# A change to a kernel

A Trainium2 kernel in raw Bass. Each change is traced through the code before it is run; then its result is given, and at the end why.

## The inputs

From the reference program:

~~~python
kernel_name = 'mk_adaln_d1_jaxref_r8_d39bb7'
~~~

The reference program's inputs, by name, type and shape:

~~~text
L0_attn_x: float32 [4, 1024, 128]
L0_attn_w_qkv: float32 [384, 128]
L0_attn_w_proj: float32 [128, 128]
L0_attn_b_proj: float32 [128]
L0_ffn_g1: float32 [128]
L0_ffn_g2: float32 [128]
L0_ffn_wq: float32 [128, 1024]
L0_ffn_wk: float32 [128, 256]
L0_ffn_wv: float32 [128, 256]
L0_ffn_wo: float32 [1024, 128]
L0_ffn_router_w: float32 [128, 8]
L0_ffn_router_b: float32 [8]
L0_ffn_w1: float32 [8, 128, 256]
L0_ffn_w2: float32 [8, 128, 256]
L0_ffn_w3: float32 [8, 256, 128]
L0_c: float32 [4, 128]
L0_wmod: float32 [128, 768]
~~~

## The kernel

This version passes the check below. Parts that the changes do not touch are left out, as marked.

~~~python
from contextlib import ExitStack
import numpy as np
import concourse.bass as bass
from concourse import mybir
F32 = mybir.dt.float32
F16 = mybir.dt.float16
BF16 = mybir.dt.bfloat16
I32 = mybir.dt.int32
U32 = mybir.dt.uint32
ALU = mybir.AluOpType
ACT = mybir.ActivationFunctionType
AX = mybir.AxisListType
P = 128
B, S, D = 4, 1024, 128
NT = S // P
HKV, G, HD = 4, 4, 64
E, HID = 8, 256
TOPK = 2
CAP = B * S // 8
NTOK = B * S
NTT = NTOK // P
WQK = 2 * 2 * P + 2 * HD + HD
W_K = 4 * P
W_V = W_K + 2 * HD
SLOTS = 8
ETILES = 40
ROUNDS = ETILES // SLOTS
WE = 2 * HID + 2 * D
DW = D + 1
LN_EPS, RMS_EPS = 1e-5, 1e-6
A_SCALE = float(1.0 / np.sqrt(8.0).astype(np.float32))
NKV = B * HKV
OBANK = [range(0, 3), range(3, 6), range(6, 8)]
BLOCKS = [(j, i) for bank in OBANK for j in range(NT) for i in bank if i >= j]
SPH = len(BLOCKS) // 4
SPR = G * SPH
VW = 2 * HD + 2
def segments(c):
    out = []
    for at, (j, i) in enumerate(BLOCKS[4 * c:4 * c + 4]):
        if out and out[-1][0] == j and out[-1][1] + out[-1][2] == i:
            out[-1][2] += 1
        else:
            out.append([j, i, 1, at])
    return out
PIECES = [(i, h) for i in range(NT - 1, -1, -1) for h in range(i // 4 + 1)]
READER = {"max": "V", "row": "A", "k": "V", "v": "V", "q": "V", "r": "V", "turn": "A", "out": "V"}
def reader(entry):
    return READER[entry[0]]
PROJ = {6: ("k", 0), 7: ("k", 1), 8: ("q", 0, 0), 9: ("r", 0, 0), 10: ("q", 0, 1), 11: ("r", 0, 1), 12: ("v",),
        14: ("q", 1, 0), 15: ("r", 1, 0), 16: ("q", 1, 1), 17: ("r", 1, 1)}
OUTP = {18: ("turn", 0), 20: ("turn", 1), 22: ("turn", 2), 24: ("turn", 3), 25: ("out", 0), 34: ("out", 1)}
SUM_AT = {9: 0, 13: 1, 18: 2}
HIGH_AT = {11: 0, 15: 1, 20: 2}
LOW_AT = {12: 0, 17: 1, 21: 2}
def side_work(first, last):
    steps = []
    for s in range(SPR):
        h, c = divmod(s, SPH)
        now = []
        maxima = not (last and h == G - 1)
        if c < 6 and maxima:
            now += [("max", h, *PIECES[2 * c + n]) for n in range(2)]
        if not last and s in PROJ:
            now.append(PROJ[s])
        if not first and s in OUTP:
            now.append(OUTP[s])
        if c == 6 and maxima:
            now.append(("row", h))
        steps.append(now)
    return steps
PROLOGUE = [PROJ[s] for s in sorted(PROJ)] + [("max", G - 1, *p) for p in PIECES] + [("row", G - 1)]
EPILOGUE = [OUTP[s] for s in sorted(OUTP)]
def count(entries, eng=None):
    return sum(1 for e in entries if eng is None or reader(e) == eng)
HIGH_AFTER = {("r", 0, 0): 0, ("v",): 1, ("r", 1, 1): 2}
NORM_AFTER = {("k", 1): 2, ("r", 0, 0): 3, ("v",): 4, ("r", 1, 1): 5}
LOW_V = [s for s in range(SPR) if s % SPH in (1, 5, 7)]
def lows(it, s, eng):
    mine = [k for k in range(SPR) if (k in LOW_V) == (eng == "V")]
    return it * len(mine) + sum(1 for k in mine if k < s)
def flat(steps):
    return [e for st in steps for e in st]
def start(it, eng=None):
    if isinstance(it, int) and it == 0:
        return count(PROLOGUE, eng)
    if isinstance(it, int) and it == NKV:
        return start(NKV - 1, eng) + count(flat(side_work(False, True)), eng)
    return it * count(flat(side_work(False, False)), eng) + (count(PROLOGUE, eng) - count(EPILOGUE, eng))
SB = 3
assert all(count(w) % SB == 0 for w in (PROLOGUE, flat(side_work(True, False)), flat(side_work(False, False))))
class Steps:
    def __init__(self, widths):
        self.width = widths
        self.chunks = []
        self.first = []
        for s, w in enumerate(widths):
            self.first.append(len(self.chunks))
            for lo in range(0, w, 4):
                self.chunks.append((s, lo, min(4, w - lo)))
        self.first.append(len(self.chunks))
        self.n = len(widths)
        self.nchunks = len(self.chunks)
    def emptied(self, c, bank):
        return (c + 1 - bank) // 2
def build(nc, x, cT, wmod, w_qkvT, w_projT, b_proj, g1, g2, w_kv, w_o, router_w, router_b, w_exp, consts,
          cos_t, sin_t, out):
    ctx = ExitStack()
    with ctx:
        def sb(name, shape, dt=F32):
            return ctx.enter_context(nc.sbuf_tensor(name, shape, dt))
        def sem(name):
            return ctx.enter_context(nc.semaphore(name))
        rows_in = nc.dram_tensor("rows_in", [ETILES * P, DW], F32).ap()
        xnT_d = nc.dram_tensor("xnT_d", [B, P, 2, S], F16).ap()
        w_d = nc.dram_tensor("w_d", [HKV, P, 2, WQK], F16).ap()
        rows_out = nc.dram_tensor("rows_out", [NTOK + ETILES * P, D], F32).ap()
        psS = ctx.enter_context(nc.psum_tensor("psS", [P, 2, 1024], F32))
        psT = ctx.enter_context(nc.psum_tensor("psT", [P, 2, 512], F32))
        psO = ctx.enter_context(nc.psum_tensor("psO", [P, 2, 512], F32))
        score_banks = [psS[:, 0, 0:512], psS[:, 0, 512:1024]]
        out_banks = [psS[:, 1, 0:512], psS[:, 1, 512:1024], psO[:, 0, :]]
        side_banks = [psT[:, 0, :], psT[:, 1, :], psO[:, 1, :]]
        psTf = psT[:, :, :].rearrange("p a b -> p (a b)")
# ... lines 125 to 138 left out
        earlier = sb("earlier", [P, P], BF16)
# ... lines 140 to 153 left out
        def carve(words, restart=False):
            if restart:
                taken[0] = 0
            a = arena[:, taken[0]:taken[0] + words]
            taken[0] += words
            assert taken[0] <= 27 * S, taken[0]
            return a
        def tiles(a, n=D):
            return a.rearrange("p (j d) -> p j d", d=n)
# ... lines 163 to 177 left out
        def half16(words):
            return carve(words).bitcast(F16)
# ... lines 180 to 191 left out
        xs = half16(2 * S).rearrange("p (r a n) -> p r a n", r=2, a=2)
        att = carve(4 * S).rearrange("p (r j n) -> p r j n", r=2, j=NT)
        wexp_all = carve(SLOTS * WE, True).rearrange("p (k n) -> p k n", k=SLOTS)
        exp_xs = carve(SLOTS * DW)
# ... lines 196 to 201 left out
        NE = NTT * E
# ... lines 203 to 224 left out
        wo = sb("wo", [P, 2, 2 * D])
        vb = sb("vb", [P, 2, NT, VW], F16)
        pmax = sb("pmax", [P, 2, NT, 2])
        hmax = sb("hmax", [P, 2, NT])
        hrow = sb("hrow", [NT, 2, P], F16)
        oinv = sb("oinv", [P, NT])
        x1 = sb("x1", [P, B, NT, D])
        hres = sb("hres", [P, B, NT, D])
        wsplit = hres[:, :, :, :].rearrange("p b j d -> p (b j d)").bitcast(F16)[:, 0:2 * HKV * WQK].rearrange(
            "p (h a n) -> p h a n", h=HKV, a=2)
        expert = sb("expert", [P, B, NT])
        wy = sb("wy", [P, B, NT])
        wx = sb("wx", [P, B, NT])
        st4 = sb("st4", [P, B, 2, NT])
        rstd4 = sb("rstd4", [P, B, NT])
        sm1, sm2 = sb("sm1", [P, NTT]), sb("sm2", [P, NTT])
        row_sum16 = sb("row_sum16", [P, B * 16], BF16)
        carry = sb("carry", [P, B, 16])
        ohm16 = sb("ohm16", [P, NTT * E], BF16)
        ntile, tend, base = (sb(n, [P, E]) for n in ("ntile", "tend", "base"))
        past7, slotf = sb("past7", [P, ETILES]), sb("slotf", [P, NTT])
        back = sb("back", [P, SLOTS], U32)
        slot = sb("slot", [P, NTT], U32)
        texp = sb("texp", [1, ETILES], I32)
        late_in = sem("late_in")
        const_in, mod_e, mod_lhs, mod_mm, mod_cp, vec = (sem("const_in"), sem("mod_e"), sem("mod_lhs"),
                                                         sem("mod_mm"), sem("mod_cp"), sem("vec"))
        xnat_in, xrow_in = sem("xnat_in"), sem("xrow_in")
        n1_V, n1_P, n1_t, n1_T = sem("norm1_vec"), sem("norm1_pool"), sem("norm1_turned"), sem("norm1_T")
        n2_V, n2_P, n2_t, n2_T = sem("norm2_vec"), sem("norm2_pool"), sem("norm2_turned"), sem("norm2_T")
        a_qkv, a_qkv_cp = sem("a_qkv"), sem("a_qkv_cp")
        a_proj, a_proj_used = sem("a_proj"), sem("a_proj_used")
        wo_in, loads_in = [sem("wo_in0"), sem("wo_in1")], [sem("loads_in0"), sem("loads_in1")]
        xn_out, xn_hi, xn_lo = sem("xn_out"), sem("xn_high"), sem("xn_low")
        wraw_in, w_hi, w_lo, w_out = sem("wraw_in"), sem("w_high"), sem("w_low"), sem("w_out")
        waited = sem("waited")
        projected, wo_used = sem("projected"), sem("wo_used")
        side_full, side_V, side_A = sem("side_full"), sem("side_read_vec"), sem("side_read_act")
        r_sum, r_hi, r_lo, qk_in = sem("rotated"), sem("high_halves"), sem("low_halves"), sem("qk_in")
        max_ready, row_in = sem("max_ready"), sem("row_in")
        b_hi, lo_V, lo_P, b_read, v_hi = (sem("high_probs"), sem("low_probs_vec"), sem("low_probs_pool"),
                                          sem("outputs_read"), sem("high_values"))
        b_scores, b_exp, b_out, b_sum, b_norm, ones_set = (sem("b_scores"), sem("b_exp"), sem("b_out"), sem("b_sum"),
                                                           sem("b_norm"), sem("ones_set"))
        rt_var, rt_rstd, rt_ready, rt_t, rt_T, rt_mm, rt_d, rt_e, rt_sum, rt_cnt = (sem(n) for n in (
            "rt_var", "rt_rstd", "rt_ready", "rt_turned", "rt_T", "rt_logits", "rt_diff", "rt_exp", "rt_row_sums", "rt_counts"))
        vecc, veck, vecr = sem("vecc"), sem("veck"), sem("vecr")
        class Att:
            def __init__(self, n):
                self.S, self.M, self.E, self.T, self.TA, self.TV, self.PV = (sem(f"{n}_{w}") for w in (
                    "scores", "max", "exp", "turned", "turned_act", "turned_vec", "pv"))
        attA = Att("a")
        a_onorm, rsum_ready, plan, final = sem("a_onorm"), sem("rsum_ready"), sem("plan"), sem("final")
        e_z, e_oh, e_rank, e_slot = sem("e_z"), sem("e_one_hot"), sem("e_ranks"), sem("e_slot")
        scat = sem("scat")
        weighted, fin_P = sem("weighted"), sem("fin_pool")
        slot_in = [sem(f"slot_in{k}") for k in range(SLOTS)]
        m_xT, m_xTc, m_ab, m_a, m_u, m_h, m_y, m_yc = (sem(n) for n in (
            "m_xT", "m_xTc", "m_ab", "m_a", "m_u", "m_h", "m_y", "m_yc"))
        m_out = [sem(f"m_out{k}") for k in range(SLOTS)]
        gath = [sem(f"gathered{b}") for b in range(B)]
        fin, out_done, zero_in, fill_ready = sem("fin"), sem("out_done"), sem("zero_in"), sem("fill_ready")
        stepsA = Steps([NT] * NT)
        N1V, N1P, N2V, N2P = 6, 4, 9, 9
        NCONST, NLATE = 3, 9
        block = ctx.enter_context(nc.Block())
        def bc_mod(b, k):
            return mod[:, b, k * D:(k + 1) * D].unsqueeze(1).to_broadcast([P, NT, D])
        def bc_tok(stat):
            return stat.unsqueeze(2).to_broadcast([P, NT, D])
        def bc_row(v):
            return v.unsqueeze(1).to_broadcast([P, NT, D])
        def m_w(k):
            return wexp_all[:, k, :]
        def m_xs(k):
            return exp_xs[:, k * DW:k * DW + D]
        def psE(k):
            return psS[:, k // 2, (k % 2) * 512:(k % 2) * 512 + 512]
        @block.sync
        def _(sp):
            def load_nat(b):
                sp.dma_start(x_nat[:, :, :], x[b].rearrange("(j p) e -> p j e", p=P)).then_inc(xnat_in, 16)
            def load_row(b):
                sp.dma_start(x_row, x[b].rearrange("(p j) e -> p j e", p=P)).then_inc(xrow_in, 16)
# ... lines 309 to 322 left out
            def load_round(it, p):
                sp.dma_start(xs[:, p, :, :], xnT_d[it // HKV]).then_inc(loads_in[p], 16)
                sp.dma_start(wkv[:, p, :, :], w_d[it % HKV]).then_inc(loads_in[p], 16)
            def load_wo(it, p):
                sp.dma_start(wo[:, p, :], w_o[it % HKV]).then_inc(wo_in[p], 16)
            def spread_qk(n, p):
                def move(dst, src):
                    sp.dma_start(dst, src).then_inc(qk_in, 16)
# ... lines 331 to 340 left out
            def spread_q_low(n, p):
                sp.wait_ge(r_lo, 3 * n + 3)
                for h in range(2):
                    sp.dma_start(qA[0:HD, p, h::2, :], qlo[HD * h:HD * h + HD, :, :]).then_inc(qk_in, 16)
            def spread_row(read, p, g):
                sp.wait_ge(side_A, read)
                sp.dma_start(qB[HD:HD + 1, p, g, :].rearrange("o (i t) -> o i t", t=P),
                             hrow[:, g % 2, :]).then_inc(row_in, 16)
# ... lines 349 to 353 left out
            for b in range(B):
# ... lines 355 to 357 left out
                if b < B - 1:
                    sp.wait_ge(n2_P, N2P * b + 2)
                    load_row(b + 1)
                else:
                    sp.wait_ge(w_out, 16)
                    sp.wait_ge(xn_out, 16 * (B - 2))
# ... lines 364 to 375 left out
            def round_loads(it, p, first, last, ahead):
# ... lines 377 to 380 left out
                def row_of(h):
                    return start(it, "A") + work.index(("row", h)) + 1
                spread_row(row_of(0), p, 1)
                spread_row(row_of(1), p, 2)
                if not last:
                    spread_qk(it + 1, 1 - p)
                spread_row(row_of(2), p, 3)
                if not last:
                    spread_q_low(it + 1, 1 - p)
                    spread_row(row_of(3), 1 - p, 0)
                if not first and not last:
                    sp.wait_ge(wo_used, it)
                    load_wo(it + 1, 1 - p)
            round_loads(0, 0, True, False, True)
            with sp.Fori(1, NKV - 3, 2) as it:
                round_loads(it, 1, False, False, True)
                round_loads(it + 1, 0, False, False, True)
            round_loads(NKV - 3, 1, False, False, True)
            round_loads(NKV - 2, 0, False, False, False)
            round_loads(NKV - 1, 1, False, True, False)
            sp.wait_ge(e_slot, 1)
            sp.wait_ge(scat, 16 * NTT)
            def load_tile(k, u):
                e = sp.value_load(texp[0:1, bass.ds(u, 1)], min_val=0, max_val=E - 1)
                sp.dma_start(m_w(k), w_exp[bass.ds(e, 1)].rearrange("o p n -> (o p) n")).then_inc(slot_in[k], 16)
                sp.dma_start(exp_xs[:, k * DW:(k + 1) * DW], rows_in[bass.ds(u * P, P), :]).then_inc(slot_in[k], 16)
# ... lines 407 to 416 left out
            for b in range(B):
                if b < 2:
                    sp.wait_ge(fin_P, b + 1)
                else:
                    sp.wait_ge(fin, b - 1)
                sp.dma_start(out[b].rearrange("(p j) e -> p j e", p=P), yg[b]).then_inc(out_done, 16)
            sp.wait_ge(out_done, 16 * B)
        @block.gpsimd
        def _(pool):
# ... lines 426 to 433 left out
            def power(dst, st):
                return pool.tensor_tensor(dst[:, :], st[:, 3, :], mhalf, ALU.pow)
            def norm1(c, part):
                if part == 0:
                    pool.wait_ge(n1_V, N1V * c + 3)
                    pool.tensor_tensor(sq1, n1, n1, ALU.mult).then_inc(n1_P, 1)
                elif part == 1:
                    pool.wait_ge(n1_V, N1V * c + 5)
                    power(rstd1, st1).then_inc(n1_P, 1)
                else:
                    pool.wait_ge(n1_V, N1V * c + 6)
                    pool.tensor_tensor(n1, n1, bc_mod(c, 1), ALU.mult).then_inc(n1_P, 1)
                    pool.wait_ge(n1_P, N1P * c + 3)
                    pool.tensor_tensor(n1, n1, bc_mod(c, 0), ALU.add).then_inc(n1_P, 1)
            def norm2(c, part):
                xb, hb = x1[:, c, :, :], hres[:, c, :, :]
                if part == 0:
# ... lines 451 to 454 left out
                    pool.tensor_tensor(xb, xb, x_row, ALU.add).then_inc(n2_P, 1)
                elif part == 1:
                    pool.wait_ge(n2_V, N2V * c + 3)
                    pool.tensor_tensor(sq2, n2, n2, ALU.mult).then_inc(n2_P, 1)
                elif part == 2:
                    pool.wait_ge(n2_V, N2V * c + 5)
                    power(rstd2, st2).then_inc(n2_P, 1)
                elif part == 3:
                    pool.wait_ge(n2_V, N2V * c + 6)
                    pool.tensor_tensor(n2, n2, bc_mod(c, 4), ALU.mult).then_inc(n2_P, 1)
# ... lines 465 to 467 left out
                    pool.tensor_tensor(sq2, hb, hb, ALU.mult).then_inc(n2_P, 1)
                elif part == 4:
                    pool.wait_ge(n2_V, N2V * c + 8)
                    power(rstd2, st2).then_inc(n2_P, 1)
                else:
                    pool.wait_ge(n2_V, N2V * c + 9)
                    pool.tensor_tensor(n2, n2, bc_row(gb1[:, :]), ALU.mult).then_inc(n2_P, 1)
            def norms(b, first, last):
                for which, part in ((2, 0), (1, 0), (2, 1), (1, 1), (2, 2), (1, 2), (2, 3), (2, 4), (2, 5)):
                    if which == 1 and not last:
                        norm1(b + 1, part)
                    if which == 2 and not first:
                        norm2(b - 1, part)
                    if (which, part) == (1, 0) and b >= 2:
                        input2_low(b - 2)
            def input2_low(c):
                pool.wait_ge(xn_hi, c + 1)
                pool.tensor_tensor(xhl[:, 1, :], xn, xhl[:, 0, :], ALU.subtract).then_inc(xn_lo, 1)
# ... lines 486 to 497 left out
            def rotated(c, n, base, p):
                rows = HD if c == 0 else P
                t = (0, 1, 0)[c]
                last = max(VEC_AT[e] for e in PROJ_V if (e[0] == "k" if c == 0 else e[0] in "qr" and e[1] == c - 1))
                pool.wait_ge(side_V, base + last + 1)
                pool.tensor_tensor(rp1[0:rows, t, :], rp1[0:rows, t, :], rp2[0:rows, t, :], ALU.add).then_inc(r_sum, 1)
            def low_half(c, n, p):
                t = (0, 1, 0)[c]
                pool.wait_ge(r_hi, 3 * n + c + 1)
                if c == 0:
                    pool.tensor_tensor(kC[0:HD, p, :], rp1[0:HD, t, :], kB[0:HD, p, :], ALU.subtract).then_inc(r_lo, 1)
                else:
                    pool.tensor_tensor(qlo[:, c - 1, :], rp1[:, t, :], qhi[:, c - 1, :], ALU.subtract).then_inc(r_lo, 1)
            PROJ_V = [e for e in PROJ.values() if e[0] in "kqr"]
            VEC_AT = {e: i for i, e in enumerate(x for x in PROLOGUE if reader(x) == "V")}
# ... lines 513 to 529 left out
            def pool_round(it, p, first, last):
                VEC_AT.clear()
                VEC_AT.update({e: i for i, e in enumerate(x for x in flat(side_work(first, last)) if reader(x) == "V")})
                for s in range(SPR):
                    if s not in LOW_V:
                        pool.wait_ge(b_hi, it * SPR + s + 1)
                        pool.tensor_tensor(pl[:, s % 4, :], pf[:, s % 4, :], ph[:, s % 4, :], ALU.subtract).then_inc(lo_P, 1)
                    if not last:
                        if s in SUM_AT:
                            rotated(SUM_AT[s], it + 1, start(it, "V"), 1 - p)
                        if s in LOW_AT:
                            low_half(LOW_AT[s], it + 1, 1 - p)
            pool_round(0, 0, True, False)
            with pool.Fori(1, NKV - 1, 2) as it:
                pool_round(it, 1, False, False)
                pool_round(it + 1, 0, False, False)
            pool_round(NKV - 1, 1, False, True)
            pool.wait_ge(rt_var, 1)
            for b in range(B):
# ... lines 549 to 565 left out
        def _(act):
            def attend(s, a, it, scale):
                def turned(st_, c):
                    sx, lo, n = s.chunks[c]
                    act.wait_ge(a.T, it * s.nchunks + c + 1)
                    act.activation(probT[:, sx % 3, lo * P:(lo + n) * P], psT[:, 0, 0:n * P], ACT.Copy).then_inc(a.TA, 1)
                done = 0
                for k in range(s.n + 2):
                    if k < s.n:
                        act.wait_ge(a.M, it * s.n + k + 1)
                        w = s.width[k] * P
                        act.activation(prob[:, k % 3, 0:w], psS[:, k % 2, 0:w], ACT.Exp,
                                       bias=(nmax if scale == 1.0 else nmaxs)[:, k % 4:k % 4 + 1], scale=scale,
                                       accum_out=sums[:, k:k + 1]).then_inc(a.E, 1)
                    if k >= 2:
# ... lines 581 to 585 left out
            def qkv_in(b):
                act.wait_ge(n1_t, b + 1)
                act.activation(hT, psS[:, 0, :], ACT.Copy).then_inc(n1_T, 1)
                act.wait_ge(a_qkv, 3 * b + 1)
                act.activation(qT, psS[:, 1, :], ACT.Copy).then_inc(a_qkv_cp, 1)
                act.wait_ge(a_qkv, 3 * b + 2)
                act.activation(kT, psS[:, 0, :], ACT.Copy).then_inc(a_qkv_cp, 1)
                act.wait_ge(a_qkv, 3 * b + 3)
                act.activation(va.rearrange("p j d -> p (j d)"), psTf, ACT.Copy).then_inc(a_qkv_cp, 1)
            def input2(c, stored, bank=psO[:, :, :].rearrange("d a n -> d (a n)")):
                act.wait_ge(n2_t, c + 1)
                if stored:
                    act.wait_ge(xn_out, 16 * c)
                    act.wait_ge(xn_lo, c)
                act.activation(xn.rearrange("d (p j) -> d j p", j=NT),
                               bank.rearrange("d (j p) -> d j p", p=P),
                               ACT.Copy).then_inc(n2_T, 1)
                act.wait_ge(n2_T, c + 1)
                act.activation(xhl[:, 0, :], xn, ACT.Copy).then_inc(xn_hi, 1)
            act.wait_ge(wraw_in, 16)
            act.activation(wsplit[:, :, 0, :], wraw, ACT.Copy).then_inc(w_hi, 1)
            qkv_in(0)
            attend(stepsA, attA, 0, A_SCALE)
            qkv_in(1)
            for b in range(1, B - 1):
                attend(stepsA, attA, b, A_SCALE)
                qkv_in(b + 1)
                input2(b - 1, b > 1)
            attend(stepsA, attA, B - 1, A_SCALE)
            input2(B - 2, True)
            input2(B - 1, True, psS[:, 0, :])
            def read(e, bank, full, p):
                act.wait_ge(side_full, full)
                src = side_banks[bank]
                if e[0] == "turn":
                    c, h = divmod(e[1], 2)
                    ins = act.activation(aT[:, c, h * 512:(h + 1) * 512], src, ACT.Copy)
                else:
                    g = (e[1] + 1) % 2
                    ins = act.activation(hrow[:, g, :], src[0:NT, 0:P], ACT.Copy)
                ins.then_inc(side_A, 1)
            p0 = list(PROLOGUE)
            for i, e in enumerate(p0):
                if reader(e) == "A":
                    read(e, i % SB, i + 1, 0)
            def high_probs(it, s):
                act.wait_ge(b_exp, it * SPR + s + 1)
                act.activation(ph[:, s % 4, :], pf[:, s % 4, :], ACT.Copy).then_inc(b_hi, 1)
            def act_round(it, p, first, last):
                steps = side_work(first, last)
                i = 0
                for s in range(SPR):
                    act.wait_ge(b_scores, it * SPR + s + 1)
                    act.activation(pf[:, s % 4, :], score_banks[s % 2], ACT.Exp).then_inc(b_exp, 1)
                    if s > 0:
                        high_probs(it, s - 1)
                    elif not first:
                        high_probs(it - 1, SPR - 1)
                    for e in steps[s]:
                        if reader(e) == "A":
                            read(e, i % SB, start(it) + i + 1, 1 - p)
                        i += 1
            act.wait_ge(xn_out, 16 * B)
            act_round(0, 0, True, False)
            with act.Fori(1, NKV - 1, 2) as it:
                act_round(it, 1, False, False)
                act_round(it + 1, 0, False, False)
            act_round(NKV - 1, 1, False, True)
            high_probs(NKV - 1, SPR - 1)
            for i, e in enumerate(EPILOGUE):
                if reader(e) == "A":
                    read(e, i % SB, start(NKV) + i + 1, 0)
            for b in range(B):
                act.wait_ge(rt_t, b + 1)
                if b >= 2:
                    act.wait_ge(rt_mm, b - 1)
                act.activation(hfT[:, b % 2, :], psS[:, b % 2, :], ACT.Copy).then_inc(rt_T, 1)
            act.wait_ge(rt_d, 1)
            act.activation(sm2[:, :], sm1[:, :], ACT.Exp).then_inc(rt_e, 1)
            with act.Fori(0, ROUNDS) as rr:
                for k in range(SLOTS):
                    act.wait_ge(m_u, rr * SLOTS + k + 1)
                    act.activation(m_hv[:, k % 4, :], m_uv[:, k % 4, :], ACT.Gelu).then_inc(m_h, 1)
        @block.tensor
        def _(pe):
            def attend(s, a, it, scores, values):
                def turn(k):
                    pe.wait_ge(a.E, it * s.n + k + 1)
                    for c in range(s.first[k], s.first[k + 1]):
                        _, lo, n = s.chunks[c]
                        if c >= 2:
                            half = s.emptied(c, c % 2)
                            cnt = s.emptied(s.nchunks, c % 2)
                            pe.wait_ge((a.TA, a.TV)[c % 2], it * cnt + half)
                        for j in range(n):
                            last = pe.transpose(psT[:, c % 2, j * P:(j + 1) * P],
                                                prob[:, k % 3, (lo + j) * P:(lo + j + 1) * P], ident)
                        last.then_inc(a.T, 1)
                def pv(k):
                    cl = s.first[k + 1]
                    for q in range(2):
                        cnt = s.emptied(s.nchunks, q)
                        n = s.emptied(cl, q)
                        if n:
                            pe.wait_ge((a.TA, a.TV)[q], it * cnt + n)
                    values(k)
                for k in range(s.n + 3):
                    if k < s.n:
                        if k >= 2:
# ... lines 695 to 709 left out
            def qkv_of(b):
# ... lines 711 to 722 left out
                mm.then_inc(a_qkv, 1)
            def turn_input2(c, used, bank=None):
                pe.wait_ge(a_proj_used, used)
                pe.wait_ge(n2_P, N2P * (c + 1))
                for j in range(NT):
                    dst = psO[:, j // 4, (j % 4) * P:(j % 4 + 1) * P] if bank is None else bank[:, j * P:(j + 1) * P]
                    last = pe.transpose(dst, n2[:, j, :], ident)
                last.then_inc(n2_t, 1)
                pe.wait_ge(n2_T, c + 1)
            def attention(b):
                pe.wait_ge(a_qkv_cp, 3 * b + 3)
                def scoresA(i):
                    for h in range(2):
                        mm = pe.matmul(psS[:, i % 2, h * 512:(h + 1) * 512], qT[:, i * P:(i + 1) * P],
                                       kT[:, h * 512:(h + 1) * 512], start=True, stop=True)
                    return mm
                def projA(i):
                    pe.wait_ge(a_onorm, b * NT + i + 1)
                    pe.matmul(psO[:, i % 2, 256:256 + D], Oj[:, i % 2, :], wproj[:, :], start=True, stop=True).then_inc(a_proj, 1)
                def valuesA(i):
                    if i >= 2:
                        pe.wait_ge(a_proj_used, b * NT + i - 1)
                    for j in range(NT):
                        mm = pe.matmul(psO[:, i % 2, 0:D], probT[:, i % 3, j * P:(j + 1) * P], va[:, j, :],
                                       start=(j == 0), stop=(j == NT - 1))
                    mm.then_inc(attA.PV, 1)
                    if i >= 1:
                        projA(i - 1)
# ... lines 751 to 761 left out
            turn_input2(B - 2, NT * B)
            def fill(e, bank, p, n):
                dst = side_banks[bank]
                kind = e[0]
                if kind in "kqrv":
# ... lines 767 to 775 left out
                    h = e[-1]
                    w0 = W_K if kind == "k" else (2 * e[1] + (kind == "r")) * P
                    for k, (c, a) in enumerate(halves):
                        mm = pe.matmul(dst, wkv[:, p, c, w0:w0 + P], xs[:, p, a, h * 512:(h + 1) * 512],
                                       start=(k == 0), stop=(k == 2))
                    return mm
                if kind == "max":
                    g, i, h = (e[1] + 1) % G, e[2], e[3]
                    if g == 0 and (i, h) == PIECES[0]:
                        pe.wait_ge(qk_in, 144 * n + 144)
                    w = min(4, i + 1 - 4 * h) * P
                    diag = h == i // 4
                    mm = pe.matmul(dst[:, 0:w], qA[:, p, g, i * P:(i + 1) * P], kC[:, p, h * 512:h * 512 + w],
                                   start=True, stop=not diag)
                    if diag:
                        mm = pe.matmul(dst[:, w - P:w], identh[:, :], maskh[:, :], start=False, stop=True)
# ... lines 792 to 796 left out
                if kind == "turn":
                    c, h = divmod(e[1], 2)
                    for i in range(4):
                        mm = pe.transpose(dst[:, i * P:(i + 1) * P], att[:, p, 4 * h + i, c * P:(c + 1) * P], ident)
                    return mm
                for j in range(4):
# ... lines 803 to 807 left out
            def before(entries, i, base):
                if i < SB:
                    for eng, sm in (("V", side_V), ("A", side_A)):
                        if not (isinstance(base[eng], int) and base[eng] == 0):
                            pe.wait_ge(sm, base[eng])
                    return
                eng = reader(entries[i - SB])
                pe.wait_ge({"V": side_V, "A": side_A}[eng], base[eng] + count(entries[:i - SB + 1], eng))
            def side(entries, i, base, p, it):
                e = entries[i]
                before(entries, i, base)
                bank = i % SB
                nxt = e[0] in ("k", "q", "r", "v") or (e[0] in ("max", "row") and e[1] == G - 1)
                prev = e[0] in ("turn", "out")
                if prev:
# ... lines 823 to 825 left out
                    if e == ("out", 0):
                        k = entries.index(("turn", 3))
                        for eng, sm in (("V", side_V), ("A", side_A)):
                            pe.wait_ge(sm, base[eng] + count(entries[:k + 1], eng))
                mm = fill(e, bank, (1 - p) if (nxt or prev) else p, it + 1 if nxt else it)
                mm.then_inc(side_full, 1)
                if e == ("r", 1, 1):
# ... lines 833 to 837 left out
            def scoresB(it, p, s):
                g, c = divmod(s, SPH)
                if c == 0:
                    pe.wait_ge(row_in, 16 * (it * G + g) + 16)
# ... lines 842 to 850 left out
            def values_parts(it, p, s):
                g, c = divmod(s, SPH)
                def part(lo, hi):
                    for n in range(lo, hi):
# ... lines 855 to 859 left out
                        if first and not (isinstance(it, int) and it == 0 and g == 0):
                            pe.wait_ge(b_read, 3 * (it * G + g) - 2 + bank)
                        dst = out_banks[bank][:, (i % 3) * VW:(i % 3 + 1) * VW]
                        pe.matmul(dst, ph[:, s % 4, n * P:(n + 1) * P], vb[:, p, j, :],
# ... lines 864 to 866 left out
                        if last:
                            mm.then_inc(b_out, 1)
                def first_part():
                    eng = "V" if s in LOW_V else "P"
                    pe.wait_ge({"V": lo_V, "P": lo_P}[eng], lows(it, s, eng) + 1)
                    part(0, 2)
# ... lines 873 to 913 left out
            def turn_rows(b):
                pe.wait_ge(rt_ready, b + 1)
                if b >= 2:
                    pe.wait_ge(rt_T, b - 1)
                for j in range(NT):
                    last = pe.transpose(psS[:, b % 2, j * P:(j + 1) * P], hf[:, b, j, 0:D], ident)
                last.then_inc(rt_t, 1)
# ... lines 921 to 954 left out
            def second(t, k, reused):
                pe.wait_ge(m_h, t + 1)
                if reused:
                    pe.wait_ge(m_yc, t - 1)
                for c in range(2):
                    mm = pe.matmul(psO[:, k % 2, 0:P], m_hv[:, k % 4, c * P:(c + 1) * P],
                                   m_w(k)[:, 2 * HID + c * D:2 * HID + (c + 1) * D], start=(c == 0), stop=(c == 1))
                mm.then_inc(m_y, 1)
# ... lines 963 to 975 left out
        def _(v):
            class Chain:
                def __init__(self, s, start, per):
                    self.s, self.start, self.n, self.per = s, start, 0, per
                def __call__(self, ins):
                    self.n += 1
                    ins.then_inc(self.s, 1)
                    v.wait_ge(self.s, self.start + self.n)
                def end(self):
                    assert self.n == self.per, (self.n, self.per)
# ... lines 986 to 1003 left out
            def centred(n, per, c, src, dst, st, part):
                at = per * c
                if part == 0:
                    v.tensor_reduce(st[:, 0, :], src, AX.X, ALU.add).then_inc(n, 1)
                    v.wait_ge(n, at + 1)
                    v.tensor_scalar(st[:, 1, :], st[:, 0, :], -1.0 / D, None, ALU.mult).then_inc(n, 1)
                else:
                    v.wait_ge(n, at + 2)
                    v.tensor_tensor(dst, src, bc_tok(st[:, 1, :]), ALU.add).then_inc(n, 1)
            def variance(n, at, sq, st, eps):
                v.tensor_reduce(st[:, 2, :], sq, AX.X, ALU.add).then_inc(n, 1)
                v.wait_ge(n, at + 1)
                v.tensor_scalar(st[:, 3, :], st[:, 2, :], 1.0 / D, eps, ALU.mult, ALU.add).then_inc(n, 1)
            def norm1(c, part):
                if part < 2:
                    if part == 0:
                        v.wait_ge(xnat_in, 16 * c + 16)
                    centred(n1_V, N1V, c, x_nat, n1, st1, part)
                elif part == 2:
                    v.wait_ge(n1_P, N1P * c + 1)
                    variance(n1_V, N1V * c + 3, sq1, st1, LN_EPS)
                else:
                    v.wait_ge(n1_P, N1P * c + 2)
                    v.tensor_tensor(n1, n1, bc_tok(rstd1[:, :]), ALU.mult).then_inc(n1_V, 1)
            def norm2(c, part):
                if part < 2:
                    if part == 0:
                        v.wait_ge(n2_P, N2P * c + 2)
                    centred(n2_V, N2V, c, x1[:, c, :, :], n2, st2, part)
                elif part == 2:
                    v.wait_ge(n2_P, N2P * c + 3)
                    variance(n2_V, N2V * c + 3, sq2, st2, LN_EPS)
                elif part == 3:
                    v.wait_ge(n2_P, N2P * c + 4)
                    v.tensor_tensor(n2, n2, bc_tok(rstd2[:, :]), ALU.mult).then_inc(n2_V, 1)
                elif part == 4:
                    v.wait_ge(n2_P, N2P * c + 7)
                    variance(n2_V, N2V * c + 6, sq2, st2, RMS_EPS)
                else:
                    v.wait_ge(n2_P, N2P * c + 8)
                    v.tensor_tensor(n2, hres[:, c, :, :], bc_tok(rstd2[:, :]), ALU.mult).then_inc(n2_V, 1)
            NORM_AT = {0: (1, 0), 1: (1, 1), 2: (2, 0), 3: (2, 1), 4: (1, 2), 5: (2, 2), 6: (1, 3), 7: (2, 3)}
            def attention(b, first, last):
                def normA(k):
# ... lines 1048 to 1057 left out
                    which, part = NORM_AT.get(k, (0, 0))
                    if which == 1 and not last:
                        norm1(b + 1, part)
                    if which == 2 and not first:
                        norm2(b - 1, part)
                attend(stepsA, attA, b, A_SCALE, normA)
                normA(NT + 2)
                normA(NT + 3)
                if not first:
                    norm2(b - 1, 4)
                    norm2(b - 1, 5)
            NVEC = 11
# ... lines 1070 to 1116 left out
            v.wait_ge(ones_set, 4)
            def read(e, bank, full, p, it, own):
                v.wait_ge(side_full, full)
                src = side_banks[bank]
                kind = e[0]
                if kind == "k":
                    h = slice(e[1] * 512, (e[1] + 1) * 512)
                    v.tensor_tensor(rp1[0:HD, 0, h], src[0:HD, :], cosb[0:HD, 1, h], ALU.mult)
                    ins = v.tensor_tensor(rp2[0:HD, 0, h], src[HD:P, :], sinb[HD:P, 1, h], ALU.mult)
                elif kind == "v":
                    both = src.rearrange("p (j d) -> p j d", d=HD)
                    v.tensor_copy(vb[:, p, :, 0:HD], both).then_inc(v_hi, 1)
                    v.wait_ge(v_hi, it + 1)
                    ins = v.tensor_tensor(vb[:, p, :, HD + 2:VW], both, vb[:, p, :, 0:HD], ALU.subtract)
                elif kind in "qr":
                    h = slice(e[2] * 512, (e[2] + 1) * 512)
                    dst, tab = (rp1, cosb) if kind == "q" else (rp2, sinb)
                    if e == ("q", 1, 0):
                        v.wait_ge(r_lo, 3 * it + 1)
                    ins = v.tensor_tensor(dst[:, 1 - e[1], h], src, tab[:, 0, h], ALU.mult)
                elif kind == "max":
                    g, i, h = (e[1] + 1) % G, e[2], e[3]
                    w = min(4, i + 1 - 4 * h) * P
                    ins = v.tensor_reduce(pmax[:, g % 2, i, h:h + 1], src[:, 0:w], AX.X, ALU.max)
                else:
                    row = (it // HKV if not isinstance(it, int) else it // HKV)
                    dst = hres[:, row, 4 * e[1]:4 * e[1] + 4, :].rearrange("p j d -> p (j d)")
                    ins = v.tensor_tensor(dst, dst, src, ALU.add)
                ins.then_inc(side_V, 1)
                if kind == "max" and (e[2], e[3]) == PIECES[-1]:
                    g = (e[1] + 1) % G
                    v.wait_ge(side_V, own + 1)
                    v.tensor_reduce(hmax[:, g % 2, :], pmax[:, g % 2, :, :], AX.X, ALU.max, negate=True).then_inc(max_ready, 1)
            def norm(it, p, g, bank, part):
                n = 3 * (it * G + g) + bank
                m = len(OBANK[bank])
                at = slice(3 * bank, 3 * bank + m)
                o = out_banks[bank][:, 0:m * VW].rearrange("p (i d) -> p i d", d=VW)
                dst = att[:, p, at, g * HD:(g + 1) * HD]
                if part == 0:
                    v.wait_ge(b_out, n + 1)
                    v.reciprocal(oinv[:, at], o[:, :, HD]).then_inc(b_sum, 1)
                    v.tensor_copy(dst, o[:, :, HD + 2:VW]).then_inc(b_sum, 1)
                elif part == 1:
                    v.wait_ge(b_sum, 2 * n + 2)
                    v.tensor_tensor(dst, dst, o[:, :, 0:HD], ALU.add).then_inc(b_read, 1)
                else:
                    v.wait_ge(b_read, n + 1)
                    v.tensor_tensor(dst, dst, oinv[:, at].unsqueeze(2).to_broadcast([P, m, HD]), ALU.mult).then_inc(b_norm, 1)
            def low_probs(it, s):
                v.wait_ge(b_hi, it * SPR + s + 1)
                v.tensor_tensor(pl[:, s % 4, :], pf[:, s % 4, :], ph[:, s % 4, :], ALU.subtract).then_inc(lo_V, 1)
            def high_half(c, n, p):
                v.wait_ge(r_sum, 3 * n + c + 1)
                t = (0, 1, 0)[c]
                if c == 0:
                    v.tensor_copy(kB[0:HD, p, :], rp1[0:HD, t, :]).then_inc(r_hi, 1)
                else:
                    v.tensor_copy(qhi[:, c - 1, :], rp1[:, t, :]).then_inc(r_hi, 1)
            own = 0
            for i, e in enumerate(PROLOGUE):
                if reader(e) == "V":
                    read(e, i % SB, i + 1, 0, 0, own)
                    own += 1
                if e in HIGH_AFTER:
                    high_half(HIGH_AFTER[e], 0, 0)
                if e in NORM_AFTER:
                    norm2(B - 1, NORM_AFTER[e])
            def vec_round(it, p, first, last):
                steps = side_work(first, last)
                i, own = 0, 0
                for s in range(SPR):
                    h, c = divmod(s, SPH)
                    between = []
                    if s >= 1 and s - 1 in LOW_V:
                        between.append(lambda s=s: low_probs(it, s - 1))
                    if s == 0 and not first and SPR - 1 in LOW_V:
                        between.append(lambda: low_probs(it - 1, SPR - 1))
                    if c >= 6:
                        between.append(lambda h=h, c=c: norm(it, p, h, 0, c % 3))
                    elif h > 0:
                        between.append(lambda h=h, c=c: norm(it, p, h - 1, 1 + c // 3, c % 3))
                    elif not first:
                        between.append(lambda c=c: norm(it - 1, 1 - p, G - 1, 1 + c // 3, c % 3))
                    if s in HIGH_AT and not last:
                        between.append(lambda s=s: high_half(HIGH_AT[s], it + 1, 1 - p))
                    for e in steps[s]:
                        if reader(e) == "V":
                            n = it - 1 if e[0] == "out" else it + 1
                            read(e, i % SB, start(it) + i + 1, 1 - p, n, start(it, "V") + own)
                            own += 1
# ... lines 1208 to 1212 left out
            vec_round(0, 0, True, False)
            with v.Fori(1, NKV - 1, 2) as it:
                vec_round(it, 1, False, False)
                vec_round(it + 1, 0, False, False)
            vec_round(NKV - 1, 1, False, True)
            for bank in (1, 2):
                for part in range(3):
                    norm(NKV - 1, 1, G - 1, bank, part)
            own = 0
            for i, e in enumerate(EPILOGUE):
                if reader(e) == "V":
                    read(e, i % SB, start(NKV) + i + 1, 0, NKV - 1, start(NKV, "V") + own)
                    own += 1
            v.wait_ge(side_V, start(NKV, "V") + count(EPILOGUE, "V"))
            ch = Chain(vecc, 0, 73)
            for b in range(B):
# ... lines 1229 to 1260 left out
            for b in range(B):
                if b == 0:
                    ch(v.memset(carry[:, 0, :], 0.0))
                else:
                    ch(v.tensor_tensor(carry[:, b, :], carry[:, b - 1, :], psO[:, 1, (b - 1) * 16:b * 16], ALU.add))
            ch(v.tensor_tensor(start_c, carry[:, :, :], psO[:, 0, 0:B * 16].rearrange("p (b a) -> p b a", b=B), ALU.add))
            for j in range(NT):
                ch(v.tensor_tensor(cntb[:, :, j, :], start_c if j == 0 else cntb[:, :, j - 1, :], ohb[:, :, j, :], ALU.add))
            ch(v.tensor_tensor(cnt[:, :, 1, :], cnt[:, :, 1, :], cnt[:, :, 0, :], ALU.add))
            ch(v.scalar_tensor_tensor(em.rearrange("p n k e -> p (n k e)"), cnt.rearrange("p n k e -> p (n k e)"), float(CAP),
# ... lines 1271 to 1312 left out
            def rows(k, stored):
                v.tensor_copy(m_xTs[:, k % 4, :], psT[:, k % 2, 0:P]).then_inc(m_xTc, 1)
                k %= SLOTS
                if stored is not None:
                    v.wait_ge(m_out[k], 16 * stored)
                v.tensor_copy(back[:, k:k + 1], exp_xs[:, k * DW + D:(k + 1) * DW])
            def outputs(t, k):
                v.wait_ge(m_y, t + 1)
                v.tensor_copy(m_yv[:, k, :], psO[:, k % 2, 0:P]).then_inc(m_yc, 1)
            def step(rr, k, ahead, behind):
                t = rr * SLOTS + k
                v.wait_ge(m_ab, t + 1)
                v.tensor_copy(m_av[:, k % 4, :], psE(k % 4)[:, 0:HID]).then_inc(m_a, 1)
                if ahead:
                    v.wait_ge(m_xT, t + 3)
                    rows(k + 2, rr + (k + 2) // SLOTS if behind or k + 2 >= SLOTS else None)
                v.wait_ge(m_a, t + 1)
                v.tensor_tensor(m_uv[:, k % 4, :], psE(k % 4)[:, HID:2 * HID], m_av[:, k % 4, :], ALU.mult).then_inc(m_u, 1)
                if behind or k >= 3:
                    outputs(t - 3, (k - 3) % SLOTS)
# ... lines 1333 to 1344 left out
            for b in range(B):
# ... lines 1346 to 1349 left out
                if b < 2:
                    ins.then_inc(weighted, 1)
                else:
                    ch(ins)
                    v.tensor_tensor(yg[b], yg[b], hres[:, b, :, :], ALU.add).then_inc(fin, 1)
            ch.end()
def kernel(**inputs):
# ... lines 1357 to 1359 left out
    def row(a):
        return np.ascontiguousarray(a.reshape(-1))
    half = HD // 2
    turned = np.concatenate([np.arange(half, HD), np.arange(half)])
    def heads(w, hs, rot):
        cols = np.concatenate([h * HD + (turned if rot else np.arange(HD)) for h in hs])
        return w[:, cols]
# ... lines 1367 to 1380 left out
    cos, sin = (np.tile(f(ticks), (1, 4)).T for f in (np.cos, np.sin))
# ... lines 1382 to 1406 left out
    args = {k: nc.dram_tensor(k + "_dram", v.shape, mybir.dt.from_np(v.dtype), kind="ExternalInput").ap()
            for k, v in arrays.items()}
    out = nc.dram_tensor("out_dram", (B, S, D), F32, kind="ExternalOutput").ap()
# ... lines 1410 to 1413 left out
~~~

## The check

Each version is built for the chip and then run in the instruction-level simulator with its race detector on. The run must end, and the outputs must be finite and agree with the reference within bounds. A version can fail by a data race, a semaphore race, a deadlock, NaN or inf, wrong values, a read of memory that it has not written, or a refusal by the build. The simulator fills memory that was never written with NaN and refuses most reads of bytes that still belong to an earlier tile.

## Change 1, to the kernel above

~~~diff
--- before.py
+++ after.py
@@ -51,8 +51,8 @@
         14: ("q", 1, 0), 15: ("r", 1, 0), 16: ("q", 1, 1), 17: ("r", 1, 1)}
 OUTP = {18: ("turn", 0), 20: ("turn", 1), 22: ("turn", 2), 24: ("turn", 3), 25: ("out", 0), 34: ("out", 1)}
 SUM_AT = {9: 0, 13: 1, 18: 2}
-HIGH_AT = {11: 0, 15: 1, 20: 2}
-LOW_AT = {12: 0, 17: 1, 21: 2}
+HIGH_AT = {11: 0, 15: 1, 21: 2}
+LOW_AT = {12: 0, 17: 1, 22: 2}
 def side_work(first, last):
     steps = []
     for s in range(SPR):
@@ -262,6 +262,7 @@
         side_full, side_V, side_A = sem("side_full"), sem("side_read_vec"), sem("side_read_act")
         r_sum, r_hi, r_lo, qk_in = sem("rotated"), sem("high_halves"), sem("low_halves"), sem("qk_in")
         max_ready, row_in = sem("max_ready"), sem("row_in")
+        b_low = sem("low_values_out")
         b_hi, lo_V, lo_P, b_read, v_hi = (sem("high_probs"), sem("low_probs_vec"), sem("low_probs_pool"),
                                           sem("outputs_read"), sem("high_values"))
         b_scores, b_exp, b_out, b_sum, b_norm, ones_set = (sem("b_scores"), sem("b_exp"), sem("b_out"), sem("b_sum"),
@@ -631,6 +632,12 @@
             def high_probs(it, s):
                 act.wait_ge(b_exp, it * SPR + s + 1)
                 act.activation(ph[:, s % 4, :], pf[:, s % 4, :], ACT.Copy).then_inc(b_hi, 1)
+            def low_outputs(it, p, g, bank):
+                m = len(OBANK[bank])
+                act.wait_ge(b_out, 3 * (it * G + g) + bank + 1)
+                o = out_banks[bank][:, 0:m * VW].rearrange("p (i d) -> p i d", d=VW)
+                act.activation(att[:, p, 3 * bank:3 * bank + m, g * HD:(g + 1) * HD], o[:, :, HD + 2:VW],
+                               ACT.Copy).then_inc(b_low, 1)
             def act_round(it, p, first, last):
                 steps = side_work(first, last)
                 i = 0
@@ -645,6 +652,13 @@
                         if reader(e) == "A":
                             read(e, i % SB, start(it) + i + 1, 1 - p)
                         i += 1
+                    h, c = divmod(s, SPH)
+                    if c == 6:
+                        low_outputs(it, p, h, 0)
+                    elif c in (0, 3) and h > 0:
+                        low_outputs(it, p, h - 1, 1 + c // 3)
+                    elif c in (0, 3) and not first:
+                        low_outputs(it - 1, 1 - p, G - 1, 1 + c // 3)
             act.wait_ge(xn_out, 16 * B)
             act_round(0, 0, True, False)
             with act.Fori(1, NKV - 1, 2) as it:
@@ -652,6 +666,8 @@
                 act_round(it + 1, 0, False, False)
             act_round(NKV - 1, 1, False, True)
             high_probs(NKV - 1, SPR - 1)
+            for bank in (1, 2):
+                low_outputs(NKV - 1, 1, G - 1, bank)
             for i, e in enumerate(EPILOGUE):
                 if reader(e) == "A":
                     read(e, i % SB, start(NKV) + i + 1, 0)
@@ -1156,11 +1172,11 @@
                 if part == 0:
                     v.wait_ge(b_out, n + 1)
                     v.reciprocal(oinv[:, at], o[:, :, HD]).then_inc(b_sum, 1)
-                    v.tensor_copy(dst, o[:, :, HD + 2:VW]).then_inc(b_sum, 1)
                 elif part == 1:
-                    v.wait_ge(b_sum, 2 * n + 2)
+                    v.wait_ge(b_low, n + 1)
                     v.tensor_tensor(dst, dst, o[:, :, 0:HD], ALU.add).then_inc(b_read, 1)
                 else:
+                    v.wait_ge(b_sum, n + 1)
                     v.wait_ge(b_read, n + 1)
                     v.tensor_tensor(dst, dst, oinv[:, at].unsqueeze(2).to_broadcast([P, m, HD]), ALU.mult).then_inc(b_norm, 1)
             def low_probs(it, s):
~~~

### Trace

1. The diff, hunk by hunk.
 - `HIGH_AT` and `LOW_AT`: the third entry moves from 20 to 21 and from 21 to 22. They touch `rp1`, `qhi`, `qlo`, `r_hi`, `r_lo`.
 - New semaphore `b_low`.
 - New ScalarE function `low_outputs`: waits `b_out`, reads an `out_banks` bank, writes `att`, increments `b_low`.
 - `act_round`: calls it at c = 6 (bank 0, head h), and at c = 0 and 3 (banks 1 and 2 of the previous head).
 - ScalarE tail: two calls, banks 1 and 2 of the last head.
 - VectorE `norm`: part 0 loses the `tensor_copy`; part 1 waits `b_low`; part 2 waits `b_sum >= n + 1`.

2. The moved entries. `rotated(2)` runs at step 18 on Pool, `high_half(2)` now at 21 on VectorE, `low_half(2)` at 22 on Pool. Each waits on a count (`r_sum >= 3n+3`, `r_hi >= 3n+3`). Does a new writer reach `rp1[:, 0, :]` before step 22? Its last projection write is `("q", 1, 1)` at 16, and the next is `("k", 0)` at step 6 of the next round. Entry `LOW_AT` 22 has 22 % 9 = 4, so Pool first does its own `pl` subtraction and then waits for VectorE's step 21. VectorE's step 21 needs no later Pool work that is printed. The inner part of `spread_qk` is left out, but the row for head 2 comes only at step 24, after both. Nothing fails here.

3. Operands. `VW` = 130, so `o[:, :, HD + 2:VW]` is 64 columns, 66 to 129. For bank 0, m = 3 and 390 of the 512 columns are viewed; for bank 2, m = 2 and 260. The destination `att[:, p, 3*bank:3*bank+m, g*64:...]` is [128, m, 64] fp32 in SBUF. ScalarE may read PSUM and write SBUF. The values are those the removed copy produced.

4. Counts. Let n = 3·(it·4 + g) + bank. ScalarE's calls run bank 0 of head 0 (c = 6, n = 0), then head 1 c = 0 (n = 1), c = 3 (n = 2), c = 6 (n = 3). In round 1 at h = 0, c = 0, the call is `low_outputs(it - 1, 1 - p, 3, 1)`, n = 10; at c = 3, n = 11. The tail gives n = 94 and 95. In every case the increment number is n + 1, in order, from one engine. `b_sum` now has one increment per n, and part 2 waits n + 1. Both agree. No printed line outside `norm` waits on `b_sum`.

5. Can ScalarE stop for ever? `BLOCKS` has 6, 15 and 15 entries, so bank 0 ends in step c = 1, bank 1 in c = 5, bank 2 in c = 8. ScalarE waits at c = 6, at the next c = 0 and at the next c = 3: five, four and four steps later. At that point it has issued `Exp` for step s and `high_probs(s - 1)`. The values of step s − 4 need `ph` and the low half of s − 4, both producible by then. The order inside `pe_round` is left out, but the ring of four `pf` slots, guarded on ScalarE only by `b_scores`, implies that the first part of s − 4 precedes scores s. VectorE waits `b_low` at c = 7, 1, 4, one step after ScalarE's call. The printed lines show no cycle.

6. Does `att` have an unordered writer or reader? In round it, ScalarE first writes half p at step 6. The previous reader of that half is the set of `turn` transposes in round it − 1 at steps 18 to 24. All four are read out by ScalarE itself after `side_full`, so the transposes are complete. VectorE's part 2 of that older value precedes the transposes through `b_norm`, on lines left out. VectorE's part 1 reads the copy only after `b_low >= n + 1`. For the arena, ScalarE waits `xn_out >= 16 * B` before round 0. This access is ordered.

7. May PE overwrite the bank too early? A first matmul into a bank waits `b_read`, raised by part 1, which waits `b_low`; ScalarE's read is therefore finished. The reciprocal read is earlier in VectorE's queue than part 1, and the Trainium skill's PSUM page calls that queue strict FIFO. Part 2 still waits `b_sum` before using `oinv`, so dropping that wait from part 1 exposes no stale scalar.

8. Is the new ScalarE read ordered against VectorE's own read of the same bank? VectorE's part 0 is:
 `v.wait_ge(b_out, n + 1)` then `v.reciprocal(oinv[:, at], o[:, :, HD])`.
 ScalarE's is `act.wait_ge(b_out, 3 * (it * G + g) + bank + 1)` then the activation on `o[:, :, HD + 2:VW]`.
 Both wait for the same count of the same semaphore. At it = 0, h = 0, c = 6, both wait `b_out >= 1` and touch `out_banks[0]`, which is `psS[:, 1, 0:512]`: one 2 KiB bank, all four quadrants. VectorE reads columns 64, 194, 324; ScalarE reads 66 to 129 and onward. The reciprocal raises `b_sum`, and ScalarE never waits on it. The activation raises `b_low`, and VectorE waits on it only in part 1. No other wait orders the pair.

9. Does it matter that both only read? The Trainium skill's page "PSUM — Partial Sum Buffer" counts a ScalarE read with a VectorE read of one bank and quadrant, even at disjoint columns, as a `PSUM_COLLISION` with wrong data returned. Before the change both reads sat on VectorE, one queue, so the pair could not arise. The middle trips (n = 10, bank 1) and the tail (n = 94, 95) repeat the same pattern. In the tail ScalarE and VectorE both go straight from the last step to these banks.

10. Weighing. Counts, values, `att` ordering and progress all close. What stays open is the unordered ScalarE and VectorE access to one PSUM bank, present for all 96 values of n. It is a bank conflict whenever the two overlap in time, and the common `b_out` gate invites overlap. What softens the forecast is that no byte is written by either side, so a detector that looks only for a write would let it pass. The likeliest failure is a data race in the form of a PSUM bank conflict, first possible at n = 0.

Verdict before the run: it fails with a data race (chance of passing: 42 in 100).

### Result

The version failed with a data race.

~~~text
PsumBankConflict: PSUM bank conflict (core 0): DVE READ(psS) and the earlier Activation READ(psS) both use PSUM bank 2, partitions 0-31, and nothing orders them: the earlier instruction is Activation instruction #106 and engine DVE is only synchronized with Activation instructions through #104.
Prior Instruction I-1627 : ACT Activation wait:S[b_out]>=1 out=[dt.float32@arena_set+23552:[[27648, 128], [256, 3], [1, 64]]] in=[dt.float32@psS_set+1090:[[2048, 128], [130, 3], [1, 64]], 0, 1, 0] func=ActivationFunctionType.Copy  update:S[low_values_out]++1
Current Instruction I-8642 : DVE Reciprocal wait:S[b_out]>=1 out=[dt.float32@oinv_set:[[8, 128], [1, 3]]] in=[dt.float32@psS_set+1088:[[2048, 128], [130, 3]]]  update:S[b_sum]++1
~~~

## Trying a fix

Step 8 found this: `low_outputs` and part 0 of `norm` share only `b_out`. Here ACT instruction #106 and the DVE Reciprocal, both at `b_out` >= 1, read PSUM bank 2 at words 1090 and 1088. The repair must order the two for every n; `b_sum` already counts the reciprocals.

~~~diff
--- before.py
+++ after.py
@@ -636,4 +636,5 @@
                 m = len(OBANK[bank])
                 act.wait_ge(b_out, 3 * (it * G + g) + bank + 1)
+                act.wait_ge(b_sum, 3 * (it * G + g) + bank + 1)
                 o = out_banks[bank][:, 0:m * VW].rearrange("p (i d) -> p i d", d=VW)
                 act.activation(att[:, p, 3 * bank:3 * bank + m, g * HD:(g + 1) * HD], o[:, :, HD + 2:VW],
~~~

The reciprocal now finishes before ScalarE's copy, and part 1 still waits for that copy through `b_low`. The next `b_sum` increment follows that part 1, so it cannot race with ScalarE's wait. The tail has the same order. The new risk is a cycle: ScalarE now stops in step s for VectorE's step s. VectorE's printed waits there need only `high_probs(s - 1)` and fills that likely precede the values of s, so a deadlock looks unlikely. Chance of passing: 86 in 100.

The patched version passed the check.

The run confirms that the added `b_sum` wait orders the copy after the reciprocal and that no deadlock follows in the simulator; the patched version was not run on a chip. It cures the fault and keeps the change, giving up the overlap of the two reads. The forecast's "need only" is false: part 0 waits on `b_out`, and `high_half` on `r_sum` at steps 15 and 21. Its "likely" guessed at left-out lines.

## Why change 1 failed

The deciding rule comes from the Trainium skill's PSUM page: two engines may not be in one bank and quadrant at once, reads included, even at disjoint columns. Before the change VectorE's single queue kept the reciprocal and the copy apart. The page reports error status 1004 and wrong data for colliding ScalarE and VectorE reads, so a chip is exposed whenever the two overlap; that is not run here.

The trace in hindsight. The forecast was right. Steps 8 and 9 decided it.

Steps 4, 9 and 10 miscount: with `NKV` = 16, `G` = 4 and three banks, n runs from 0 to 191, so the tail calls have n = 190 and 191, not 94 and 95, and there are 192 values of n, not 96. The increments still match, so the verdict does not rest on this. Step 9 also says that in the tail both engines "go straight from the last step to these banks"; ScalarE first runs `high_probs(NKV - 1, SPR - 1)`, which does not order its read against VectorE's.

The result settles the doubt in step 10 whether a detector "that looks only for a write would let it pass": the check reports a READ against a READ. It also places the failure at n = 0, as step 10 said. Step 5's finding of no cycle leaned on the order inside `pe_round`, which is left out; the patched version keeps the ScalarE calls, adds a wait to each and runs to the end. No second fault showed.

To carry over. When one of two accesses to the same PSUM bank and quadrant moves to another engine, check that a semaphore orders the two, even if both are reads; a shared producer count does not, and disjoint columns do not help.
